# A change to a kernel

A Trainium2 kernel in raw Bass. Each change is traced through the code before it is run; then its result is given, and at the end why.

## The inputs

From the reference program:

~~~python
kernel_name = 'mk_macaron_d1_jaxref_r4_f051a0'
_drawn_inputs = setup_inputs
def setup_inputs(seed: int=0):
    np.random.seed(seed)
    _w = jnp.asarray
    def _L0_attn_setup():
        import jax, jax.numpy as jnp
        import numpy as np
        B, T, D = (2, 512, 512)
        QH, KVH = (16, 4)
        HD = D // QH
        def rotate_half(x):
            d = x.shape[-1] // 2
            return jnp.concatenate([-x[..., d:], x[..., :d]], axis=-1)
        def rope_tables(head_dim, seq_len, theta=10000.0):
            freqs = 1.0 / theta ** (jnp.arange(0, head_dim, 2, dtype=jnp.float32) / head_dim)
            t = jnp.arange(seq_len, dtype=jnp.float32)
            ang = t[:, None] * freqs[None, :]
            cos = jnp.tile(jnp.cos(ang), (1, 2))
            sin = jnp.tile(jnp.sin(ang), (1, 2))
            return (cos, sin)
        def apply_rope(x, cos, sin):
            c = cos[None, None, :, :]
            s = sin[None, None, :, :]
            return x * c + rotate_half(x) * s
        key = jax.random.key(seed)
        kx, kq, kk, kv, ko = jax.random.split(key, 5)
        scale = D ** (-0.5)
        return {'x': jax.random.normal(kx, (B, T, D), dtype=jnp.float32), 'wq': jax.random.normal(kq, (D, D), dtype=jnp.float32) * scale, 'wk': jax.random.normal(kk, (D, KVH * HD), dtype=jnp.float32) * scale, 'wv': jax.random.normal(kv, (D, KVH * HD), dtype=jnp.float32) * scale, 'wo': jax.random.normal(ko, (D, D), dtype=jnp.float32) * scale}
    _L0_attn_in = _L0_attn_setup()
    def _L0_ffn_setup():
        import jax, jax.numpy as jnp
        import numpy as np
        N_EXPERTS = 8
        TOP_K = 2
        D_MODEL = 512
        D_FF = 256
        BATCH, SEQ = (2, 512)
        def _trunc_normal(key, shape, fan_in):
            std = jnp.sqrt(1.0 / 3.0) / jnp.sqrt(float(fan_in))
            return jax.random.truncated_normal(key, -2.0, 2.0, shape, dtype=jnp.float32) * std
        key = jax.random.key(seed)
        kx, kr, k1, k2, k3 = jax.random.split(key, 5)
        x = jax.random.normal(kx, (BATCH, SEQ, D_MODEL), dtype=jnp.float32)
        router_w = jax.random.uniform(kr, (N_EXPERTS, D_MODEL), dtype=jnp.float32, minval=-1.0, maxval=1.0) / jnp.sqrt(float(D_MODEL))
        w1 = _trunc_normal(k1, (N_EXPERTS, D_MODEL, D_FF), D_MODEL)
        w2 = _trunc_normal(k2, (N_EXPERTS, D_MODEL, D_FF), D_MODEL)
        w3 = _trunc_normal(k3, (N_EXPERTS, D_FF, D_MODEL), D_FF)
        return {'x': x, 'router_w': router_w, 'w1': w1, 'w2': w2, 'w3': w3}
    _L0_ffn_in = _L0_ffn_setup()
    _d = {'L0_attn_x': _L0_attn_in['x'], 'L0_attn_wq': _L0_attn_in['wq'], 'L0_attn_wk': _L0_attn_in['wk'], 'L0_attn_wv': _L0_attn_in['wv'], 'L0_attn_wo': _L0_attn_in['wo'], 'L0_ffn_router_w': _L0_ffn_in['router_w'], 'L0_ffn_w1': _L0_ffn_in['w1'], 'L0_ffn_w2': _L0_ffn_in['w2'], 'L0_ffn_w3': _L0_ffn_in['w3']}
    _x0 = _d['L0_attn_x']
    _d['L0_attn_x'] = jax.random.normal(jax.random.fold_in(jax.random.key(seed), 1), (1, 2048, 512), dtype=_x0.dtype)
    del _x0
    return _d
def setup_inputs(seed=0):
    import zlib
    import numpy as np
    out = dict(_drawn_inputs(seed))
    spreads = {}
    factors = {}
    for name, (base, spread) in spreads.items():
        noise = np.random.default_rng([zlib.crc32(name.encode()), seed]).standard_normal(out[name].shape)
        drawn = base * np.exp(spread * noise) if base else spread * noise
        out[name] = jnp.asarray(drawn.astype(out[name].dtype))
    for name, factor in factors.items():
        out[name] = (out[name] * factor).astype(out[name].dtype)
    return out
~~~

## The kernel

This version passes the check below. Parts that the changes do not touch are left out, as marked.

~~~python
from contextlib import ExitStack
import concourse.bass as bass
from concourse import mybir
P = 128
T = 2048
D = 512
NT = T // P
NE = 8
FF = 256
NJ = 39
QH = 16
HD = 32
KVH = 4
NB = 4
BQ = 512
# ... lines 16 to 52 left out
class Sems:
    def __init__(self, nc, ctx):
        self.nc, self.ctx, self.made = nc, ctx, {}
# ... lines 56 to 59 left out
class Count:
    def __init__(self, sem):
        self.sem, self.n = sem, 0
# ... lines 63 to 65 left out
class Area:
    def __init__(self, nc, at, end):
        self.nc, self.at, self.end = nc, at, end
    def __call__(self, name, shape, dt=F32):
# ... lines 70 to 72 left out
        t = self.nc.alloc_sbuf_tensor_at(name, shape, dt, offset=self.at)
        self.at += -(-n // 32) * 32
        assert self.at <= self.end, (name, self.at, self.end)
        return t
class Ring:
    def __init__(self):
        self.where, self.uses = {}, {}
        self.set_banks(list(range(8)))
    def set_banks(self, ids, at=0):
        self.ids, self.n = ids, at
    def oldest_first(self):
        return self.ids[self.n + 1:] + self.ids[:self.n + 1]
    def take(self, key):
        self.n = (self.n + 1) % len(self.ids)
        bank = self.ids[self.n]
        self.where[key] = (bank, self.uses.get(bank, 0))
        self.uses[bank] = self.uses.get(bank, 0) + 1
class Box:
# ... lines 91 to 169 left out
def memory(nc, ctx, g):
    ctx.enter_context(nc.sbuf_tensor("fence", [P, (END - BASE) // 4 - 8], F32))
# ... lines 172 to 178 left out
    g.mT = nc.alloc_sbuf_tensor_at("mT", [8, BQ], F32R, offset=keep.at)
    g.SM = keep("SM", [P, BQ])
# ... lines 181 to 189 left out
    g.Qs = [nc.alloc_sbuf_tensor_at(f"Qs{b}", [P, QH, BQ], F32R, offset=Q0 + 32 * KB1 * b) for b in range(NB)]
# ... lines 191 to 215 left out
    a.P4 = [t(f"P4{i}", [P, 4, BQ]) for i in range(2)]
    ot0 = t("OT0", [P, 4, BQ])
# ... lines 218 to 221 left out
    a.OTs = [ot0, low("OT1", [P, 4, BQ])]
    g.R1 = router_memory(1, low, t, 1)
    big = Area(nc, Q1, Q2)
    a.P4 += [big(f"P4{i}", [P, 4, BQ]) for i in range(2, 4)]
    a.CH = big("CH", [P, 4, BQ])
    a.CD = big("CD", [P, 4, BQ])
# ... lines 228 to 231 left out
def dve_variance(g, R, c0, c1, k):
# ... lines 233 to 238 left out
    dve.tensor_scalar(sm[:, 0, c0:c1], R.mv[:, c0:c1, 1], 1e-5, None, ALU.add).then_inc(s(f"var{R.f}"), 1)
# ... lines 240 to 243 left out
def dve_newton(g, var, sd, y, t):
# ... lines 245 to 251 left out
    dve.tensor_scalar(t, t, -0.5, 1.5, ALU.mult, ALU.add).then_inc(dv.sem, 1)
# ... lines 253 to 255 left out
def dve_newton_of_one(g, var, sd, y, t):
# ... lines 257 to 261 left out
    dve.tensor_scalar(t, t, -0.5, 1.5, ALU.mult, ALU.add).then_inc(dv.sem, 1)
# ... lines 263 to 269 left out
def dve_room(g, R, q):
    s, dve, old = g.s, g.nc.vector, q - R.nx
    if old >= 0:
        dve.wait_ge(s(f"xst{R.f}_{old % R.nx}"), 16 * (old // R.nx + 1))
        bank, use = g.ring.where[("turn", R.f, 4 * old + 3)]
# ... lines 275 to 279 left out
def sp_store_xn(g, R, q):
# ... lines 281 to 283 left out
    sp.dma_start(g.xnd[R.f][512 * q:512 * q + 512, :].rearrange("(i p) d -> p i d", p=P),
                 R.XN[:, o:o + 4, :]).then_inc(s(f"xst{R.f}_{q % R.nx}"), 16)
def pe_take(g, key):
    bank, use = g.ring.where[key]
    if use:
        g.nc.tensor.wait_ge(g.s(f"free{bank}"), use)
    return bank
def pe_busy(g, n):
    for _ in range(n):
        g.nc.tensor.matmul(bk(g, 3), g.KB[:, CB_ONE:CB_ONE + P], g.KB[:, 0:512], start=True, stop=True)
def pe_turn(g, R, i):
# ... lines 295 to 298 left out
    bank = pe_take(g, ("turn", R.f, i))
# ... lines 300 to 302 left out
def act_turn(g, R, i):
    s, act = g.s, g.nc.scalar
    bank, use = g.ring.where[("turn", R.f, i)]
    act.wait_ge(s(f"full{bank}"), use + 1)
    if i >= R.nt:
        b0, u0 = g.ring.where[("best" if R.f else "logits", R.f, (i - R.nt) // 4)]
        act.wait_ge(s(f"full{b0}"), u0 + 1)
    act.copy(R.xT[:, i % R.nt, :], bk(g, bank)).then_inc(s(f"free{bank}"), 1)
def pe_logits(g, R, q):
# ... lines 312 to 314 left out
    bank = pe_take(g, ("logits", R.f, q))
    for c0, c1, k in [(0, 3, k) for k in range(4)] + [(3, 4, k) for k in range(4)]:
        if k == 0:
            for c in range(c0, c1):
                b0, u0 = g.ring.where[("turn", R.f, 4 * q + c)]
                pe.wait_ge(s(f"free{b0}"), u0 + 1)
# ... lines 321 to 324 left out
def dve_logits(g, R, q):
    s, dve = g.s, g.nc.vector
    bank, use = g.ring.where[("logits", R.f, q)]
    dve.wait_ge(s(f"full{bank}"), use + 1)
    dve.tensor_copy(R.lg, bk(g, bank)[:, 0:P]).then_inc(s(f"free{bank}"), 1)
def pe_best(g, R, q):
    s, pe = g.s, g.nc.tensor
    b0, u0 = g.ring.where[("logits", R.f, q)]
    pe.wait_ge(s(f"free{b0}"), u0 + 1)
    bank = pe_take(g, ("best", R.f, q))
    pe.transpose(bk(g, bank)[:, 0:P], R.lg, g.ident).then_inc(s(f"full{bank}"), 1)
def dve_best(g, R, q):
    s, dve, dv = g.s, g.nc.vector, g.dv
    bank, use = g.ring.where[("best", R.f, q)]
# ... lines 339 to 345 left out
    ins.then_inc(s(f"free{bank}"), 1)
def first_order():
    def turns(q):
        return [("turn", 0, 4 * q + c) for c in range(4)]
    order = turns(0) + turns(1)
    for q in range(4):
        order += [("logits", 0, q), ("best", 0, q)] + (turns(q + 2) if q < 2 else [])
    return order
def first_plan(g):
    for key in first_order():
# ... lines 356 to 394 left out
def pe_first(g):
    for kind, _, i in first_order():
        if kind == "turn":
            pe_turn(g, g.R0, i)
        elif kind == "logits":
# ... lines 400 to 425 left out
def load_up(g, f, eng, lo, hi):
    for e in ORDER[f][lo:hi]:
        for h, w in enumerate((g.d["L0_ffn_w1"], g.d["L0_ffn_w2"])):
            eng.dma_start(
                g.W[f].WR[:, e * 2048:e * 2048 + 2048].rearrange("p (k h f) -> p k h f", k=4, h=2)[:, :, h, :],
                w[e].rearrange("(k p) f -> p k f", p=P)).then_inc(g.s(f"up{f}_{e}"), 16)
# ... lines 432 to 435 left out
def act_high(g, f, i):
    s, act, e = g.s, g.nc.scalar, ORDER[f][i]
    c = slice(e * 2048, e * 2048 + 2048)
    act.wait_ge(s(f"up{f}_{e}"), 32)
# ... lines 440 to 452 left out
def dve_route(g, f, R, low_in_between=None):
# ... lines 454 to 458 left out
    bank, use = g.ring.where[("best", f, 3)]
    dve.wait_ge(s(f"free{bank}"), use + 1)
# ... lines 461 to 473 left out
    dve.tensor_tensor(r.A[:], ps.OH[:, 0, :, :], r.OH[:, 1], ALU.add).then_inc(rt.sem, 1)
# ... lines 475 to 480 left out
    dve.tensor_reduce(ps.tl, r.cm[:], AX.X, ALU.add).then_inc(rt.sem, 1)
# ... lines 482 to 485 left out
    dve.tensor_reduce(r.ba[:], r.c8[:], AX.X, ALU.add).then_inc(rt.sem, 1)
    dve.wait_ge(rt.sem, rt.up())
    dve.wait_ge(s(f"rank{f}"), 1)
    dve.scalar_tensor_tensor(
        out=r.SL[:], in0=r.ba[:].unsqueeze(1).to_broadcast([P, NT, NE]), scalar=128.0,
        in1=bk(g, 0)[:, 0:P].rearrange("p (i e) -> p i e", e=NE), op0=ALU.mult, op1=ALU.add).then_inc(rt.sem, 1)
# ... lines 492 to 496 left out
    dve.tensor_reduce(ps.SF.rearrange("p (k i) -> p k i", k=2), r.OH[:], AX.X, ALU.add).then_inc(rt.sem, 1)
# ... lines 498 to 506 left out
    dve.tensor_scalar(ps.we, r.wd[:, 1, :], 1.0, 2.0, ALU.add, ALU.mult).then_inc(rt.sem, 1)
# ... lines 508 to 530 left out
    dve.tensor_tensor(ps.en, r.ba[:], ps.tl, ALU.add).then_inc(rt.sem, 1)
# ... lines 532 to 535 left out
    dve.tensor_reduce(ps.EF, r.cj[:], AX.X, ALU.add).then_inc(rt.sem, 1)
# ... lines 537 to 549 left out
    else:
        dve.tensor_scalar(r.TD[:], sl[:, 2 * NJ:3 * NJ], g.Kc[:, C_PAD + 1:C_PAD + 2], g.Kc[:, C_PAD:C_PAD + 1],
                          ALU.mult, ALU.add)
# ... lines 553 to 556 left out
    if f == 0:
        dve.tensor_tensor(r.DI[:], r.TD[:], sl[:, 0:NJ], ALU.add).then_inc(rt.sem, 1)
    else:
        dve.tensor_tensor(r.TF[:], r.TD[:], sl[:, 0:NJ], ALU.add).then_inc(rt.sem, 1)
        dve.wait_ge(rt.sem, rt.up())
        for h in range(2):
            ins = dve.tensor_scalar(r.DI2[:, h, :], r.TF[:], 2.0, float(h), ALU.mult, ALU.add)
# ... lines 564 to 570 left out
def pe_route(g, f):
    s, pe, r, at = g.s, g.nc.tensor, g.r[f], g.routed[f]
    one = g.KB[:, CB_ONE:CB_ONE + P]
    pe.wait_ge(s(f"route{f}"), at["A"])
# ... lines 575 to 583 left out
    for q in range(4):
        pe.wait_ge(s(f"route{f}"), at["LL", q])
# ... lines 586 to 598 left out
def pool_experts(g, f, before_adding):
    s, pool, r, x = g.s, g.nc.gpsimd, g.r[f], g.x[f]
    b = f * NJ
    def gather(j):
        if j >= NG:
            pool.wait_ge(s("xgT"), b + j - NG + 1)
        pool.indirect_dma_start(
            out=x.XG[:, j % NG, :], out_offset=None, in_=g.xnd[f][:, :],
            in_offset=bass.IndirectOffsetOnAxis(ap=r.TK[:, j:j + 1], axis=0)).then_inc(s(f"xg{f}_{j % NG}"), 16)
    pool.wait_ge(s(f"route{f}"), g.routed[f]["TK"])
    nx = (g.R0, g.R1)[f].nx
    for n in range(nx):
        pool.wait_ge(s(f"xst{f}_{n}"), 16 * (4 // nx))
# ... lines 612 to 618 left out
    def add(j, h):
        pool.wait_ge(s("y"), b + j + 1)
        if j == 0 and h == 0:
            before_adding()
        elif j:
            pool.wait_ge(s(f"add_{h}"), 16 * j)
        pool.indirect_dma_start(
            out=g.out.rearrange("t (h d) -> (t h) d", h=2),
            out_offset=bass.IndirectOffsetOnAxis(ap=r.DI2[:, h, j:j + 1], axis=0),
            in_=x.Y[:, j % 3, h * FF:h * FF + FF], in_offset=None, compute_op=ALU.add).then_inc(s(f"add_{h}"), 16)
    gather(NG - 1)
    pool.wait_ge(s(f"route{f}"), g.routed[f]["DI"])
    for j in range(NJ):
# ... lines 632 to 635 left out
        else:
            add(j, 0)
            if j + NG < NJ:
                gather(j + NG)
            add(j, 1)
def pe_experts(g, f):
# ... lines 642 to 645 left out
    def transp(j):
        pe.wait_ge(s(f"xg{f}_{j % NG}"), 16 * (j // NG + 1))
# ... lines 648 to 654 left out
    def up(j):
# ... lines 656 to 662 left out
        for n, (part, w) in enumerate(((x.XH, W.WH), (x.XH, W.WL), (x.XL, W.WH))):
# ... lines 664 to 680 left out
    def down(j):
# ... lines 682 to 687 left out
        if j < NJ - 1:
            for n, (part, w) in enumerate(((x.GH, x.DH), (x.GH, x.DL), (x.GL, x.DH))):
# ... lines 690 to 744 left out
def dve_experts(g, f):
# ... lines 746 to 768 left out
    def weigh(j):
# ... lines 770 to 777 left out
    for j in range(NJ + 1):
# ... lines 779 to 786 left out
        if j >= 1:
            weigh(j - 1)
# ... lines 789 to 791 left out
def tops_of(G):
    return [("top", G, h, c, k) for h in range(4) for c in range(4) for k in range(G // 4 + 1)]
def pe_top(g, key):
    s, pe = g.s, g.nc.tensor
    _, G, h, c, k = key
    b = G // 4
    n = BQ if k < b else (c + 1) * P
    bank = pe_take(g, key)
    pe.matmul(bk(g, bank)[:, 0:n], g.Qs[b][0:96, G % 4 * 4 + h, c * P:c * P + P], g.Ks[0:96, G % 4, k * BQ:k * BQ + n],
              start=True, stop=True).then_inc(s(f"full{bank}"), 1)
def dve_top(g, key):
    s, dve = g.s, g.nc.vector
    _, G, h, c, k = key
    b = G // 4
    n = BQ if k < b else (c + 1) * P
# ... lines 807 to 809 left out
    if k < b:
        dve.tensor_reduce(dst, bk(g, bank)[:, 0:n], AX.X, ALU.max).then_inc(s(f"free{bank}"), 1)
    else:
        dve.tensor_tensor_reduce(
            out=bk(g, bank)[:, 0:n], in0=bk(g, bank)[:, 0:n], in1=g.KB[:, CB_MASK + BQ - n:CB_MASK + BQ], scale=1.0,
            scalar=-3.0e38, op0=ALU.add, op1=ALU.max, accum_out=dst).then_inc(s(f"free{bank}"), 1)
def dve_found(g, G):
# ... lines 817 to 819 left out
    dve.wait_ge(s(f"free{b0}"), u0 + 1)
    dve.tensor_reduce(g.NM[:], g.PM[:, G % 2, :, 0:G // 4 + 1], AX.X, ALU.max, negate=True).then_inc(dv.sem, 1)
    dve.wait_ge(dv.sem, dv.up())
    if G:
        b1, u1 = g.ring.where[("found", G - 1)]
# ... lines 825 to 829 left out
def dve_found_in_bank(g, G):
# ... lines 831 to 833 left out
    dve.wait_ge(s(f"free{b0}"), u0 + 1)
    bank, use = g.ring.where[("found", G)]
    dve.wait_ge(s(f"free{bank}"), use)
# ... lines 837 to 839 left out
    b1, u1 = g.ring.where[("found", G - 1)]
# ... lines 841 to 845 left out
def pe_found(g, G):
# ... lines 847 to 849 left out
    bank = pe_take(g, ("found", G))
# ... lines 851 to 853 left out
def act_found(g, G):
    s, act = g.s, g.nc.scalar
    bank, use = g.ring.where[("found", G)]
    act.wait_ge(s(f"full{bank}"), use + 1)
    act_shared(g, ("found", G))
    act.copy(g.mT[:], bk(g, bank)[0:8, :]).then_inc(s(f"free{bank}"), 1)
def act_shared(g, key):
    at = g.shared.index(key)
    if at == 0:
        return
    kind, G = g.shared[at - 1]
    if kind == "found":
        g.nc.scalar.wait_ge(g.s("md"), 16 * G + 16)
    else:
        bank, use = g.ring.where[("tsum", G)]
        g.nc.scalar.wait_ge(g.s(f"full{bank}"), use + 1)
def sp_found(g, G):
    s, sp, md = g.s, g.nc.sync, g.md[G]
    bank, use = g.ring.where[("found", G)]
    h = G % 4 * 4
    sp.wait_ge(s(f"free{bank}"), use + 1)
    sp.dma_start(md, g.mT[:].bitcast(F32)).then_inc(s("md"), 16)
    sp.wait_ge(s("md"), 16 * G + 16)
    if G >= 4:
        sp.wait_ge(s(f"top{G % 4}"), 16 * (G // 4))
    sp.dma_start(g.Qs[G // 4][96:98, h:h + 4, :].bitcast(F32),
                 md.rearrange("(a h) n -> a h n", a=2)).then_inc(s(f"top{G % 4}"), 16)
def in_parts(i):
    return i < 14
def project_plan(g):
    ring = g.ring
    ring.set_banks([5, 6, 7])
    ahead = [key for G in range(4) for key in tops_of(G)]
    g.fill = {i: [] for i in range(NT + 1)}
    g.found = {i: [] for i in range(NT + 1)}
    told = 0
    for i in range(NT + 1):
        if i < NT:
            total = 24 if in_parts(i) else 8
            for done in range(1, total + 1):
                if (total - done) % (total // 8) == 0 and done > total // 4 and i > 4 and ahead:
                    g.fill[i].append((done, ahead.pop(0)))
                    ring.take(g.fill[i][-1][1])
        else:
            for key in ahead:
                g.fill[i].append((0, key))
                ring.take(key)
            ahead = []
# ... lines 902 to 904 left out
        if told < (64 - len(ahead)) // 16:
            g.found[i].append(told)
            ring.take(("found", told))
            told += 1
    assert told == 4
    g.shared = [("found", G) for G in range(4)]
# ... lines 911 to 915 left out
def sp_project(g):
# ... lines 917 to 944 left out
    for i in range(2, NT + 4):
# ... lines 946 to 949 left out
        for G in g.found.get(i - 3, ()):
            sp_found(g, G)
def pool_project(g):
# ... lines 953 to 955 left out
    for i in range(4, NT):
        b = i % 4
        pool.wait_ge(s(f"xa{b}"), 16 * (i // 4 + 1))
        for h in range(2):
            if h:
                pool.wait_ge(*halves_on(g, i, 1))
            pool.dma_start(p.X[:, b, :], g.yd[T * h + i * P:T * h + i * P + P, :], accum_op=ALU.add).then_inc(
# ... lines 963 to 969 left out
def dve_project(g):
# ... lines 971 to 973 left out
    def norm(i):
        b = i % 4
        if i < 4:
            dve.wait_ge(s(f"xa{b}"), 16)
            dve.wait_ge(s(f"st{i}"), 32)
            for h in range(2):
                dve.tensor_tensor(p.X[:, b, :], p.X[:, b, :], p.ST[:, 2 * i + h, :], ALU.add).then_inc(dv.sem, 1)
# ... lines 981 to 987 left out
        dve.tensor_scalar(p.sm[:, 0:1], p.mv[:, b, 1:2], 1e-5, None, ALU.add).then_inc(s("pvar"), 1)
    def scale(i):
# ... lines 990 to 999 left out
    def rope_split(i):
# ... lines 1001 to 1003 left out
        turn = lambda lo: p.cs[:, b, lo:lo + 16].unsqueeze(1).to_broadcast([P, 20, 16])
# ... lines 1005 to 1009 left out
        dve.tensor_tensor(hd(p.t2[:])[:, :, 0:16], qk[:, :, 16:32], turn(32), ALU.mult)
        dve.tensor_tensor(hd(p.t2[:])[:, :, 16:32], qk[:, :, 0:16], turn(48), ALU.mult).then_inc(s("rope"), 1)
        dve.wait_ge(s("rope"), i + 1)
        dve.tensor_tensor(p.t1[:], p.t1[:], p.t2[:], ALU.add).then_inc(s("rsum"), 1)
# ... lines 1014 to 1016 left out
        if i + 2 < NT:
            scale(i + 2)
# ... lines 1019 to 1024 left out
    def weights():
        for j, (o, n) in enumerate(((0, 512), (512, 256))):
# ... lines 1027 to 1032 left out
    scale(0)
    norm(1)
    low(0)
    scale(1)
    norm(2)
    for i in range(NT + 1):
        for _, key in g.fill[i]:
            dve_top(g, key)
        for G in g.found[i]:
# ... lines 1042 to 1046 left out
def act_project(g):
# ... lines 1048 to 1063 left out
    def stack(i):
        for q in range(5):
# ... lines 1066 to 1072 left out
            act.copy(dst, src).then_inc(s(f"free{bank}"), 1)
# ... lines 1074 to 1088 left out
    for i in range(NT + 1):
# ... lines 1090 to 1097 left out
        for G in g.found[i]:
# ... lines 1099 to 1102 left out
def pe_project(g):
# ... lines 1104 to 1114 left out
    def qkv(i):
# ... lines 1116 to 1127 left out
        for j, (part, w) in enumerate(passes):
            if in_parts(i):
                if j == 0 and i == 0:
                    pe.wait_ge(s("wqh"), 2)
                elif j == 1 and i == 0:
                    pe.wait_ge(s("wql"), 2)
                elif j == 2:
                    pe.wait_ge(s("pxl"), i + 1)
            for o, n in ((0, 512), (512, 256)):
                for k in range(4):
                    ins = pe.matmul(g.bank[i % 2][:, o // 512, 0:n], part[:, k * P:k * P + P], w[:, k, o:o + n],
                                    start=(j == 0 and k == 0), stop=(j == len(passes) - 1 and k == 3))
                    done += 1
                    if done == total:
                        ins.then_inc(s("pP"), 1)
                    if done in tops:
                        if i == 5 and done == min(tops):
                            for q in range(5):
                                b0, u0 = g.ring.where[("stack", 3, q)]
                                pe.wait_ge(s(f"free{b0}"), u0 + 1)
                        pe_top(g, tops[done])
    def stack(i):
        pe.wait_ge(s("pN"), i + 1)
        for q in range(5):
            bank = pe_take(g, ("stack", i, q))
            for h in range(4):
                ins = pe.transpose(bk(g, bank)[0:96, h * P:h * P + P], Nf[:, 4 * q + h, :], ident)
            ins.then_inc(s(f"full{bank}"), 1)
    pe_busy(g, 14)
    pe.wait_ge(s("st0"), 32)
    pe_busy(g, 19)
    transp(0)
    pe_busy(g, 3)
    for i in range(NT + 1):
        if i < NT:
            qkv(i)
        if i == NT:
            for _, key in g.fill[NT]:
                pe_top(g, key)
        if i + 1 < NT:
            transp(i + 1)
        if i >= 1:
            stack(i - 1)
        for G in g.found[i]:
            pe_found(g, G)
def first(b, k):
    return max(0, k - 4 * b) * P
TILES = [(G, k) for G in range(4 * NB) for k in range(4 * (G // 4) + 4)]
LAST = {G: n for n, (G, k) in enumerate(TILES)}
MASKED = {n: i for i, n in enumerate(n for n, (G, k) in enumerate(TILES) if k >= G // 4 * 4)}
FIRST_SUMS = 8
def added_by_pool(G):
    return {2: (1, 2, 4, 5, 7), 3: (1, 2, 4, 5, 7, 8, 10)}.get(G // 4, ()) if G < 15 else ()
def added_by_dma(G):
    return {2: (0, 3, 6), 3: (0, 3, 6, 9)}.get(G // 4, ()) if G < 15 else ()
def added_by_dve(G):
    return tuple(range(12)) if G == 15 else ()
def summed_by_pe(G):
    others = added_by_pool(G) + added_by_dma(G) + added_by_dve(G)
    return [k for k in range(4 * (G // 4) + 4) if k not in others]
def numbered(tiles):
    return {n: i for i, n in enumerate(tiles)}
LINKS = numbered(n for n, (G, k) in enumerate(TILES) if k in added_by_pool(G)[1:])
COPIED = numbered(n for n, (G, k) in enumerate(TILES) if k in added_by_dma(G)[:1])
MERGED = {G: n for n, (G, k) in enumerate(TILES) if added_by_dma(G) and k == 4 * (G // 4)}
ONTO = numbered(n for n, (G, k) in enumerate(TILES) if k in added_by_dma(G)[1:] or MERGED.get(G) == n)
PAIRED = numbered(n for n, (G, k) in enumerate(TILES) if k in added_by_dve(G)[1:])
SUMMED = numbered(n for n, (G, k) in enumerate(TILES) if k in summed_by_pe(G))
def buffer_of(n):
    return n % 2 if TILES[n][0] < 8 else n % 4
def held_before(n):
    return max((m for m in range(n) if buffer_of(m) == buffer_of(n)), default=None)
def link_with(n):
    G, k = TILES[n]
    first_two = added_by_pool(G)[:2]
    return LINKS[n + first_two[1] - k] if k == first_two[0] else LINKS[n]
def finish_plan(b):
    todo = [[("proj", b, c)] for c in range(4)]
    todo += [[("stats", b, c)] for c in range(4)]
    todo += [[("store", b), ("solve", b)]]
# ... lines 1208 to 1218 stand in the diff
        put(at, ("xo", b))
        put(at + 10, ("xoy", b, 0))
        put(at + 22, ("xoy", b, 1))
    for n, (G, k) in enumerate(TILES):
        b = G // 4
# ... lines 1224 to 1233 stand in the diff
                    told += 1
            due = later.pop(at, [])
            plan += due
            free = free or any(step[0] == "tsum" for step in due)
            if copying:
                plan.append(("foundcopy", copying.pop()))
            if j == 1 and extra:
                plan += extra.pop(0)
            if j == 3 and n:
                if known and known[0][0] <= at and free and n - 1 not in LAST.values():
                    copying.append(known.pop(0)[1])
                    plan.append(("solvemax", copying[0]))
                plan.append(("weigh", n - 1))
                if copying:
                    plan.append(("found", copying[0]))
                if n - 1 in LAST.values():
                    G0 = TILES[n - 1][0]
                    plan.append(("out", G0))
                    free = False
                    put(at + 4, ("tsum", G0))
                    put(at + 8, ("even", G0))
                    if G0 % 4 == 3:
                        if b == 1:
                            residual(at + 2, 0)
                        until = at + (34 if b == 1 else 9)
                        put(until, ("finish", G0 // 4))
                        residual(until + 62, G0 // 4 + 1)
            for step in [p for p in plan[-8:] if p[0] == "finish"]:
                plan.remove(step)
                extra += finish_plan(step[1])
        if (G, k) == (12, 1):
            plan.append(("up1", 0))
        if k == 0:
            assert told > G, (told, G)
    assert not later and not extra and not ahead, (later, extra, len(ahead))
    plan += [("weigh", len(TILES) - 1), ("out", 15), ("up1", 4), ("split1", 0), ("split1", 1), ("split1", 2), ("tsum", 15), ("even", 15)]
    for c in range(6):
        if c < 4:
            plan += [("proj", 3, c), ("norm1", c)]
        if c >= 2:
            plan.append(("turn", 12 + c - 2))
        if c < 4:
            plan.append(("split1", 3 + c))
    plan += [("split1", 7), ("logits", 3), ("best", 3), ("store", 3)]
    ring.set_banks([5, 6, 7], ring.n)
    g.lent, g.back = range(7, 13), {}
    first_sums = [SUMMED[n] for n, (G, k) in enumerate(TILES) if G - 1 in g.lent and k == summed_by_pe(G)[0]]
    last = max(at for at, step in enumerate(plan) if step[0] == "top")
    g.wide = min(4 * step[1] + step[2] for step in plan[last + 8:] if step[0] == "score")
    for step in plan:
        if step == ("score", g.wide // 4, g.wide % 4):
            g.wide_after = {bank: ring.uses[bank] for bank in (5, 6)}
            ring.set_banks([7])
        elif step == ("out", 15):
            ring.set_banks([5, 6, 7])
        elif step[0] == "even" and step[1] in g.lent:
            ring.set_banks([4] + ring.oldest_first(), -1)
        elif step[0] == "weigh" and SUMMED.get(step[1]) in first_sums:
            g.back[TILES[step[1]][0]] = ring.uses[4]
            ids = [bank for bank in ring.oldest_first() if bank != 4]
            ring.set_banks(ids, len(ids) - 1)
        if step[0] in ("top", "proj", "tsum", "even", "found"):
            ring.take(step)
        elif step[0] in ("turn", "logits", "best"):
            ring.take((step[0], 1, step[1]))
        if step[0] == "out":
            g.shared.append(("tsum", step[1]))
        elif step[0] == "foundcopy":
            g.shared.append(("found", step[1]))
    g.plan = plan
def all_projected(g, wait):
    wait(g.s("kone"), KVH)
    wait(g.s("ones"), 1)
    wait(g.s("pv"), NT)
    for bank in (5, 6, 7):
        wait(g.s(f"free{bank}"), g.projected[bank])
def score_bank(g, i):
    return i % 3 if i < g.wide else (5, 6, g.wide % 3, (g.wide + 1) % 3, (g.wide + 2) % 3)[(i - g.wide) % 5]
def pe_attend(g):
    s, pe, a, ident = g.s, g.nc.tensor, g.a, g.ident
    all_projected(g, pe.wait_ge)
    def score(n, j):
        G, k = TILES[n]
        o, i = first(G // 4, k), 4 * n + j
        if k == 0 and j == 0:
            pe.wait_ge(s(f"top{G % 4}"), 16 * (G // 4 + 1))
        bank = score_bank(g, i)
        if g.wide <= i < g.wide + 2:
            pe.wait_ge(s(f"free{bank}"), g.wide_after[bank])
        elif i > g.wide:
            pe.wait_ge(s("exp"), i - 4)
        elif i >= 3:
            pe.wait_ge(s("exp"), i - 2)
        pe.matmul(bk(g, bank)[:, o:BQ], g.Ks[0:98, G % 4, k * P:k * P + P], g.Qs[G // 4][0:98, G % 4 * 4 + j, o:BQ],
                  start=True, stop=True).then_inc(s("score"), 1)
    def weigh(n):
        G, k = TILES[n]
        o, b, q, last = first(G // 4, k), G // 4, G % 4, n == LAST[G]
        pe.wait_ge(s("exp"), 4 * n + 4)
        if n in MASKED:
            pe.wait_ge(s("mask"), MASKED[n] + 1)
        if k == 0 and G:
            pe.wait_ge(s("oT"), G)
        for h in range(4):
            ins = pe.matmul(bk(g, 3)[32 * h:32 * h + 32, o:BQ], g.V[:, k, q * HD:q * HD + HD],
                            a.P4[buffer_of(n)][:, h, o:BQ], start=(k == 0), stop=last)
        ins.then_inc(s("weigh"), 1)
        if last and G >= FIRST_SUMS:
            if G in MERGED:
                pe.wait_ge(s("onto"), 16 * (ONTO[MERGED[G]] + 1))
            else:
                pe.wait_ge(s("paired"), len(PAIRED))
            for h in range(4):
                ins = pe.matmul(bk(g, 4)[32 * h:32 * h + 32, :], g.ones[:], a.CD[:, h, :], start=False, stop=False)
            ins.then_inc(s("chain"), 1)
        if n in SUMMED:
            fresh = k == summed_by_pe(G)[0]
            if fresh and G:
                pe.wait_ge(s("sm"), G)
            if fresh and G in g.back:
                pe.wait_ge(s("free4"), g.back[G])
            for h in range(4):
                ins = pe.matmul(bk(g, 4)[32 * h:32 * h + 32, o:BQ], g.ones[:], a.P4[buffer_of(n)][:, h, o:BQ],
                                start=fresh, stop=last)
            ins.then_inc(s("sum"), 1)
    def tsum(key):
        bank = pe_take(g, key)
        pe.wait_ge(s("sm"), key[1] + 1)
        for c in range(4):
            ins = pe.transpose(bk(g, bank)[:, c * P:c * P + P], g.SM[:, c * P:c * P + P], ident)
        ins.then_inc(s(f"full{bank}"), 1)
    def even(key):
        b0, u0 = g.ring.where[("tsum", key[1])]
        pe.wait_ge(s(f"free{b0}"), u0 + 1)
# ... lines 1368 to 1373 left out
    def proj(key):
        _, b, c = key
# ... lines 1376 to 1378 left out
        b0, u0 = g.ring.where[("even", 4 * b + 3)]
        if c == 0:
            b1, u1 = g.ring.where[("even", 4 * b + 2)]
            pe.wait_ge(s(f"free{b1}"), u1 + 1)
        if b == 3:
            pe.wait_ge(s("exp"), 4 * len(TILES))
        if b == 3 and c < 3:
            pe.wait_ge(s("norm"), c + 1)
        else:
            pe.wait_ge(s(f"free{b0}"), u0 + 1)
# ... lines 1389 to 1391 left out
    for step in g.plan:
        kind = step[0]
        if kind == "even" and step[1] in g.lent:
            pe.wait_ge(s("sm"), step[1] + 1)
        if kind == "score":
            score(step[1], step[2])
        elif kind == "weigh":
            weigh(step[1])
        elif kind == "top":
            pe_top(g, step)
        elif kind == "found":
            pe_found(g, step[1])
        elif kind == "tsum":
            tsum(step)
        elif kind == "even":
            even(step)
        elif kind == "proj":
            proj(step)
        elif kind == "turn":
# ... lines 1411 to 1413 left out
        elif kind == "logits":
            pe_logits(g, g.R1, step[1])
        elif kind == "best":
            pe_best(g, g.R1, step[1])
def act_attend(g):
    s, act, a = g.s, g.nc.scalar, g.a
    scale = float(HD) ** -0.5
    all_projected(g, act.wait_ge)
    def exp(n, j):
        G, k = TILES[n]
        o, i, old = first(G // 4, k), 4 * n + j, held_before(n)
        act.wait_ge(s("score"), i + 1)
        if j == 0 and old is not None:
            act.wait_ge(s("weigh"), old + 1)
            if old in SUMMED:
                act.wait_ge(s("sum"), SUMMED[old] + 1)
# ... lines 1430 to 1433 left out
            elif TILES[old][0] == 15:
# ... lines 1435 to 1437 left out
        act.activation(a.P4[buffer_of(n)][:, j, o:BQ], bk(g, score_bank(g, i))[:, o:BQ], ACT.Exp, scale=scale).then_inc(s("exp"), 1)
    def out(G):
        b = G // 4
        act.wait_ge(s("weigh"), LAST[G] + 1)
        if b >= 2 and G % 4 == 0:
            bank, use = g.ring.where[("proj", b - 2, 3)]
            act.wait_ge(s(f"full{bank}"), use + 1)
        act.copy(a.OTs[b % 2][:, G % 4, :], bk(g, 3)).then_inc(s("oT"), 1)
        act.wait_ge(s("sum"), SUMMED[LAST[G]] + 1)
        act_shared(g, ("tsum", G))
        act.copy(g.SM[:], bk(g, 4)).then_inc(s("sm"), 1)
    for step in g.plan:
        kind = step[0]
        if kind == "score":
# ... lines 1452 to 1454 left out
        elif kind == "foundcopy":
            act_found(g, step[1])
        elif kind == "solve":
# ... lines 1458 to 1460 left out
        elif kind == "turn":
# ... lines 1462 to 1464 left out
def pool_attend(g):
    s, pool, a = g.s, g.nc.gpsimd, g.a
    all_projected(g, pool.wait_ge)
    def mask(n):
        G, k = TILES[n]
        o, p4 = first(G // 4, k), a.P4[buffer_of(n)]
# ... lines 1471 to 1473 left out
    def link(n):
        G, k = TILES[n]
# ... lines 1476 to 1482 left out
        for h in range(4):
            pool.wait_ge(s("exp"), 4 * n + h + 1)
            ins = pool.tensor_tensor(to[:, h, :], two[:, h, :], one[:, h, :], ALU.add)
        ins.then_inc(s("link"), 1)
    def onto(n):
        G, k = TILES[n]
# ... lines 1489 to 1498 left out
        pool.dma_start(a.CD[:], one[:], accum_op=ALU.add).then_inc(s("onto"), 16)
    for step in g.plan:
        if step[0] == "score" and step[2] == 3:
# ... lines 1502 to 1508 left out
        elif step[0] == "xoy":
            _, b, h = step
# ... lines 1511 to 1514 left out
            pool.dma_start(a.XO[:], g.yd[T * h + BQ * b:T * h + BQ * b + BQ, :].rearrange("(i p) d -> p i d", p=P),
                           accum_op=ALU.add).then_inc(s("xoy"), 16)
        elif step[0] == "split1" and step[1] < NE - 1:
            pool_low(g, 1, step[1])
def dve_attend(g):
    s, dve, a = g.s, g.nc.vector, g.a
    all_projected(g, dve.wait_ge)
    def add(key):
        _, b, c = key
        bank, use = g.ring.where[key]
        dve.wait_ge(s(f"full{bank}"), use + 1)
        if c == 0:
            dve.wait_ge(s("xoy"), 32 * b + 32)
        dve.tensor_tensor(a.XO[:, c, :], bk(g, bank), a.XO[:, c, :], ALU.add).then_inc(s(f"free{bank}"), 1)
    def pair(n):
# ... lines 1530 to 1535 left out
        for h in range(4):
            dve.wait_ge(s("exp"), 4 * n + h + 1)
            ins = dve.tensor_tensor(a.CD[:, h, :], two[:, h, :], a.P4[buffer_of(n)][:, h, :], ALU.add)
        ins.then_inc(s("paired"), 1)
    def proj_added(b, c):
        bank, use = g.ring.where[("proj", b, c)]
        dve.wait_ge(s(f"free{bank}"), use + 1)
    def tsum(key):
        bank, use = g.ring.where[key]
        if key[1]:
            b0, u0 = g.ring.where[("even", key[1] - 1)]
            dve.wait_ge(s(f"full{b0}"), u0 + 1)
        dve.wait_ge(s(f"full{bank}"), use + 1)
        dve.reciprocal(a.R[:], bk(g, bank).rearrange("p (c j d) -> p c j d", c=4, j=4)[:, :, :, 0]).then_inc(
            s(f"free{bank}"), 1)
    def even(key):
        G = key[1]
# ... lines 1553 to 1556 left out
        if G < 15:
            dve.tensor_tensor(o, o, bk(g, bank), ALU.mult).then_inc(s(f"free{bank}"), 1)
            return
        for c in range(4):
            v = slice(c * P, c * P + P)
            ins = dve.tensor_tensor(o[:, v], o[:, v], bk(g, bank)[:, v], ALU.mult)
            ins.then_inc(s("norm") if c < 3 else s(f"free{bank}"), 1)
    for step in g.plan:
        kind = step[0]
        if kind == "top":
            dve_top(g, step)
        elif kind == "solvemax":
            dve_found_in_bank(g, step[1])
        elif kind == "score":
            if step[2] == 3 and step[1] in PAIRED:
                pair(step[1])
        elif kind == "tsum":
            tsum(step)
        elif kind == "even":
            even(step)
        elif kind == "proj":
            add(step)
        elif kind == "stats":
            proj_added(step[1], step[2])
            dve_stats(g, g.R1, a.XO, step[2])
        elif kind == "solve":
# ... lines 1583 to 1585 left out
        elif kind == "scale":
# ... lines 1587 to 1596 left out
        elif kind == "logits":
            dve_logits(g, g.R1, step[1])
        elif kind == "best":
            dve_best(g, g.R1, step[1])
def sp_attend(g):
# ... lines 1602 to 1604 left out
    def rows(t, b):
        return t[BQ * b:BQ * b + BQ, :].rearrange("(i p) d -> p i d", p=P)
    def copied(n):
        G = TILES[n][0]
# ... lines 1609 to 1612 left out
    for step in g.plan:
        kind, b = step[0], step[1] if len(step) > 1 else None
        if kind == "foundcopy":
            sp_found(g, b)
        elif kind == "score" and step[2] == 3 and b in COPIED:
            copied(b)
        elif kind == "xo":
            sp.wait_ge(s("score"), 64)
# ... lines 1621 to 1624 left out
        elif kind == "store":
            bank, use = g.ring.where[("proj", b, 3)]
            sp.wait_ge(s(f"free{bank}"), use + 1)
            sp.dma_start(rows(g.out, b), a.XO[:]).then_inc(s("stored"), 16)
        elif kind == "scale" and step[2] == 3:
# ... lines 1630 to 1632 left out
        elif kind == "up1":
            if b:
                sp.wait_ge(s("weigh"), len(TILES))
                sp.wait_ge(s("sum"), len(SUMMED))
                sp.dma_start(g.W[1].K[:], d["consts"][:, 0:C_ZERO]).then_inc(s("kf1"), 16)
            else:
                sp.wait_ge(s("score"), 4 * LAST[11] + 4)
# ... lines 1640 to 1646 left out
def build(nc, d, out):
    ctx = ExitStack()
    with ctx:
# ... lines 1650 to 1656 left out
        g.md = [nc.dram_tensor(f"top_{G}", [8, BQ], F32, kind="Internal").ap() for G in range(4 * NB)]
# ... lines 1658 to 1673 left out
        for bank in range(8):
            pe.wait_ge(s(f"free{bank}"), 3)
# ... lines 1676 to 1761 left out
~~~

## The check

Each version is built for the chip and then run in the instruction-level simulator with its race detector on. The run must end, and the outputs must be finite and agree with the reference within bounds. A version can fail by a data race, a semaphore race, a deadlock, NaN or inf, wrong values, a read of memory that it has not written, or a refusal by the build. The simulator fills memory that was never written with NaN and refuses most reads of bytes that still belong to an earlier tile.

## Change 1, to the kernel above

~~~diff
--- before.py
+++ after.py
@@ -1208,11 +1208,32 @@
     todo += [[("scale", b, c)] for c in range(4)]
     todo += [[("turn", 4 * b + c)] for c in range(4)]
     return todo + [[("logits", b)], [("best", b)]]
+DVE_SHARE = 0.81
+class Load:
+    PE = {"proj": 15, "tsum": 3, "even": 4, "found": 3, "turn": 2, "logits": 5, "best": 1}
+    DVE = {"proj": 3, "stats": 3, "solve": 6, "scale": 2.5, "tsum": 1, "even": 3, "solvemax": 3, "logits": 1.5, "best": 4.5}
+    def __init__(self):
+        self.pe = self.dve = 0.0
+    def add(self, plan, counted):
+        for step in plan[counted:]:
+            kind = step[0]
+            if kind in ("score", "weigh"):
+                G, k = TILES[step[1]]
+                wide = (BQ - first(G // 4, k)) / BQ
+                self.pe += wide if kind == "score" else wide * (8 if step[1] in SUMMED else 4) + 1
+            elif kind == "top":
+                wide = 1 if step[4] < step[1] // 4 else (step[3] + 1) / 4
+                self.pe += wide
+                self.dve += 0.6 + 2.3 * wide
+            else:
+                self.pe += self.PE.get(kind, 0)
+                self.dve += self.DVE.get(kind, 0)
+        return len(plan)
 def attend_plan(g):
     ring, plan = g.ring, []
     ahead = [key for G in range(4, 4 * NB) for key in tops_of(G)]
     later = {}
-    told, weight, given, extra, known, copying, free = 4, 0.0, 0.0, [], [], [], True
+    told, extra, known, copying, free, load, counted = 4, [], [], [], True, Load(), 0
     def put(at, step):
         later.setdefault(at, []).append(step)
     def residual(at, b):
@@ -1224,10 +1245,11 @@
         for j in range(4):
             at = 4 * n + j
             plan.append(("score", n, j))
-            weight += (BQ - first(b, k)) / BQ
-            while ahead and given < 1.1 * weight:
+            counted = load.add(plan, counted)
+            for _ in range(2):
+                if not ahead or load.dve > DVE_SHARE * load.pe:
+                    break
                 key = ahead.pop(0)
-                given += 1 if key[4] < key[1] // 4 else (key[3] + 1) / 4
                 plan.append(key)
                 if not ahead or ahead[0][1] != key[1]:
                     known.append((at + 1, key[1]))
~~~

### Trace

1. Hunk by hunk.
- Hunk 1 adds `DVE_SHARE` and class `Load`. It runs only at build time and touches no buffer.
- Hunk 2 replaces `weight, given` by `load, counted`.
- Hunk 3 changes where the `("top", G, h, c, k)` steps enter the plan, with at most two per score. This indirectly moves `solvemax`, `found` and `foundcopy`, ring banks 4 to 7 with their `free`/`full` counts, `g.wide`, `g.wide_after`, `g.back`, and the reuse of `g.PM[:, G % 2]`, `g.mT` and `g.SM`.

2. Does `Load.add` index each step correctly? `("score", n, j)` and `("weigh", n)` put the tile at `step[1]`. In a top, `step[4]` is k, `step[1]` is G and `step[3]` is c, the same fields that `given` used. Other kinds go through `.get(kind, 0)`, so `("up1", 0)` is harmless. `first`, `TILES` and `SUMMED` are module names defined above. The removed variables have no remaining printed reader.

3. Can `plan.remove(step)` leave `counted` beyond the plan? Counting runs right after the score is appended. A `finish` enters later in the same j through `due`, and is removed in that same j. The next count therefore sees a consistent list. This closes.

4. Are all tops placed, and soon enough? `assert told > G` is weaker than what the engines need. The PE's score (G,0,0) waits for `top{G % 4}`, which comes from SP after the ACT copy of PE's `found`. A `found(G)` behind that score would hang while the assert still held. Margins must be computed.

Cost of one G's tops in DVE units less 0.81 of its PE units:
- b=1: 32 tops, 32*0.6 + 2.3*26 = 79, less 21 = 57.9.
- b=2: 48 tops, 125.4 - 34 = 91.4.
- b=3: 64 tops, 171.8 - 47 = 124.8.

5. Income during b=0: per G the scores are 10 and the weighs 8*2.5 + 4 = 24, so four G's give 136 and 0.81*136 = 110. The tsum/even pairs add about 1.7 each, giving about 114. The first trip has pe = 1 and dve = 0, so two tops go in. By tile 16 nearly two G's are done, against one needed (57.9). The cap of two allows 128 tops in 64 scores and does not bind on the total.

6. Income during b=1: 26 + 60 + 10 = 96 PE, times 0.81, less 7 DVE, gives about 71 per G. `finish(0)` nets about 14: proj brings 60 PE against 12 DVE, and stats, solve, scale and best take most of the rest back. Start of G5: about 185 against 116 needed. G6: 270 against 174. G7: 341 against 232. G8: 412 against 323.

7. Income during b=2: eight unsummed tiles cost 5 each and the summed four cost 24. Thus 42 + 64 + 10 = 116, giving about 87 per G, plus about 14 for `finish(1)`. G9: 513 against 415. G10: 600 against 506. G11: 687 against 598. G12: 774 against 722, a margin of 52. At about 1.8 per score that is about 28 scores.

8. Income during b=3: scores 58, weighs 55 + 9 + 24 = 88, plus 10, gives 156 and about 119 per G, plus `finish(2)`. G13: 907 against 847. G14: 1026 against 972. G15: 1145 against 1097, a margin of 48, about 26 scores. All tops end around the middle of G14, so `not ahead` holds and `told` reaches 16 in time.

9. How late can `found` follow `known`? The pop needs j == 3, `known[0][0] <= at`, `free`, and n-1 not a last tile. `out` clears `free`, and `tsum` at `at + 4` is in `due` at j == 3 of the following tile, before the test, so it is set again. The delay is at most about 8 scores, with the copy one score later. The margins of 26 to 28 scores exceed it, so the suspected hang of step 4 closes.

10. Can top(G+2) overwrite `PM[:, G % 2]` before `solvemax(G)` reads it? A G has at least 32 tops, and two per score is the limit, so top(G+2) begins at least 16 scores after G is known. `solvemax(G)` comes within about 8. The plan order on DVE is right. The Trainium skill's VectorE page warns that same-engine program order does not by itself make a dependent read safe. The read in `dve_found_in_bank` and the lines around `dst` in `dve_top` are left out. Some 16 scores' worth of tops, each with bank waits, separates the two.

11. `mT` shares its start with `SM`. `foundcopy` is appended at the next j, before the next possible `out`, and `act_shared` waits for `md` or for tsum's `full`. `g.shared` is rebuilt from the new order, so it names the true predecessor. `sp_found` also waits for `free{bank}` before reading. This closes.

12. Ring banks: `solvemax(G)` uses the bank of `("found", G)`. Between those two steps only `weigh` is appended, so no other taker enters. Tops that land in loaned bank 4 come after `even`, whose PE step waits `sm`; later takers wait `free4`. `g.back` records all the uses of bank 4 at the first summed weigh, and PE waits for them before it accumulates with start. The new pacing changes the banks and the counts, which are taken from the same plan. PE and DVE traverse tops in one order, so two consecutive tops cannot form a cycle: each waits only for earlier holders.

13. `g.wide` is the first score after the last top plus eight entries, in G14. By then `even(12)`, in G13, has passed, so no loan interferes with `[7]`. `wide_after` holds the uses of 5 and 6 at that point, and PE waits for exactly those. Score wide+2 uses bank wide % 3, last used by wide-3; `exp >= wide - 2` covers it. Score wide+5 reuses bank 5 and waits for `exp` wide+1, covering score wide. `found(15)`, `tsum(14)` and `even(14)` use bank 7 one after another behind `free7`. At `("out", 15)` the ring returns to 5 to 7, after the last weigh has waited for all `exp`.

14. `up1` 0 still sits at (12,1). `told > 11` has long held there, so no top of G ≤ 11 can follow that load. `finish`, `residual`, `tsum` and `even` are keyed on `at`, not on tops, so `later` and `extra` drain as before. The waits on lines 1640 to 1646 are left out and unchanged.

15. Weighing: no instruction kind, operand or wait is added; only the order moves, and the ring bookkeeping derives from it. The riskiest item is score (G,0) for G12 to G15 against its `found`, covered by the 26 to 28 score margin, with `assert told > G` as partial guard. The second is `PM` reuse, closed by two tops per score. The remaining risk lies in hidden lines that assume spacing. The forecast is a pass.

Verdict before the run: it passes the check (chance of passing: 87 in 100).

### Result

The version deadlocked.

~~~text
DeadlockException: Deadlock detected!
simulate(): machine quiescent with 41 timeline(s) still parked — deadlock:
  core 0 I-13744: parked on SemWait { wait: SyncWait { sync_type: semaphore, id: 137, ant_name: Some("free5"), wait_mode: sem_ge_imm, wait_value: Some(248), wait_reg: None }, receive_overhead_ns: 29 }
  core 0 I-15764: parked on SemWait { wait: SyncWait { sync_type: semaphore, id: 210, ant_name: Some("score"), wait_mode: sem_ge_imm, wait_value: Some(557), wait_reg: None }, receive_overhead_ns: 4 }
  core 0 I-17516: parked on SemWait { wait: SyncWait { sync_type: semaphore, id: 217, ant_name: Some("chain"), wait_mode: sem_ge_imm, wait_value: Some(7), wait_reg: None }, receive_overhead_ns: 11 }
  core 0 I-9154: parked on SemWait { wait: SyncWait { sync_type: semaphore, id: 137, ant
~~~

## Why change 1 failed

Another version passed the same check. Against the failing version:

~~~diff
--- before.py
+++ after.py
@@ -1300,8 +1300,8 @@
     ring.set_banks([5, 6, 7], ring.n)
     g.lent, g.back = range(7, 13), {}
     first_sums = [SUMMED[n] for n, (G, k) in enumerate(TILES) if G - 1 in g.lent and k == summed_by_pe(G)[0]]
-    last = max(at for at, step in enumerate(plan) if step[0] == "top")
-    g.wide = min(4 * step[1] + step[2] for step in plan[last + 8:] if step[0] == "score")
+    last = max(at for at, step in enumerate(plan) if step[0] in ("top", "foundcopy"))
+    g.wide = min(4 * step[1] + step[2] for step in plan[last + 2:] if step[0] == "score")
     for step in plan:
         if step == ("score", g.wide // 4, g.wide % 4):
             g.wide_after = {bank: ring.uses[bank] for bank in (5, 6)}
~~~

`g.wide` is the first score at or after `plan[last + 8:]`, counted only from the last top. From there PE's scores take over bank 5, waiting for `g.wide_after[bank]`, which includes every earlier `ring.take`.

The new pacing moves the last top. If it falls at j = 3 of tile 137 (score 551, likely), `at + 1` delays `solvemax` to j = 3 of tile 138. The entries after it are weigh, four scores, solvemax, weigh, `found` (+8), and score 556 (+9). So `g.wide` = 556, ahead of its `foundcopy`, because `copying.pop()` follows the score append.

PE then waits for `free5` ≥ 248 before score 556. That count needs ACT's `act_found`, likely of G 15 in bank 5. ACT's order puts exp of 556 first, which waits for `score` ≥ 557. Neither moves; the message prints both values and the other parked waits follow.

The repair counts `foundcopy` in `last`, so the takeover comes after ACT's copy. That removes the cycle. The deciding rule is in the code: each engine runs its plan in order, and a bank's count must not need a later step of the engine that waits. The semaphore cycle is in the program itself, so a chip would hang too (not run).

The trace in hindsight. Step 13 went wrong: "`found(15)`, `tsum(14)` and `even(14)` use bank 7 one after another". It assumed that `found(15)` is taken after `g.wide`. "PE waits for exactly those" was accepted without asking who posts them and when.

The pieces were on the page. Step 8's 26 scores of margin put the last top near score 550, and step 9 put the found later and the copy one score after it. Counting eight plan entries from a last top at j = 3 lands on `found`, and the next score, which becomes `g.wide`, stands before `foundcopy`.

The old pacing, recounted, needs `1.1 * weight` > 503. The last top is then at score 541, and `plan[last + 8]` is score 545, just after the `foundcopy` that follows score 544, if no other step intervenes. That coincidence protected the passing kernel. Step 12's no-cycle argument covered only tops, and step 15 ranked the wrong risk.

To carry over. When a change moves steps in a static plan, recount every fixed entry offset such as `last + 8`, and check that each count captured there is posted by steps that come before the waiting one on every engine involved.
